# A change to a kernel

A Trainium2 kernel in raw Bass. Each change is traced through the code before it is run; then its result is given, and at the end why.

## The inputs

From the reference program:

~~~python
kernel_name = 'mk_prb_d1_jaxref_r4_6e888b'
~~~

The reference program's inputs, by name, type and shape:

~~~text
L0_attn_x: float32 [8, 1024, 256]
L0_attn_Wq: float32 [256, 256]
L0_attn_bq: float32 [256]
L0_attn_Wk: float32 [256, 256]
L0_attn_bk: float32 [256]
L0_attn_Wv: float32 [256, 256]
L0_attn_bv: float32 [256]
L0_attn_Wo: float32 [256, 256]
L0_attn_bo: float32 [256]
L0_ffn_Wg: float32 [256, 8]
L0_ffn_W1: float32 [8, 256, 352]
L0_ffn_W2: float32 [8, 256, 352]
L0_ffn_W3: float32 [8, 352, 256]
L0_ffn_Ws1: float32 [256, 704]
L0_ffn_Ws2: float32 [256, 704]
L0_ffn_Ws3: float32 [704, 256]
~~~

## The kernel

This version passes the check below. Parts that the changes do not touch are left out, as marked.

~~~python
from contextlib import ExitStack
import numpy as np
import concourse.bass as bass
from concourse import mybir
F32 = mybir.dt.float32
F32R = mybir.dt.float32r
I32 = mybir.dt.int32
ALU = mybir.AluOpType
ACT = mybir.ActivationFunctionType
AX = mybir.AxisListType
P = 128
NB, S, D = 8, 1024, 256
N = NB * S
NH, HD = 16, 16
NE, HE = 8, 352
HS = 2 * HE
HC = ((0, 128), (128, 128), (256, 96))
SC = ((0, 128), (128, 128), (256, 128), (384, 128), (512, 96), (608, 96))
NSC = len(SC)
GT = 512
NG = N // GT
NT = N // P
BT = 256
NBLK = (2 * N - NE) // BT + NE
NSLOT = NBLK * BT
NCMP = N // BT
NPAIR = NB * NH // 2
# ... lines 28 to 34 left out
PAIR_AT = (3, 6)
# ... lines 36 to 53 stand in the diff
        self.e, self.sem, self.seen = e, sem, {}
    def wait_ge(self, name, value):
# ... lines 56 to 73 stand in the diff
    part = "F"
    def run(self):
# ... lines 76 to 79 left out
        for half in range(2):
# ... lines 81 to 87 left out
        for half in range(2):
# ... lines 89 to 131 left out
            self.load_pair(2, i)
# ... lines 133 to 153 stand in the diff
                self.split_block(1, 0)
            if b < NBLK - 1:
                self.slot_columns(b + 1)
            self.block_up(b, 1)
            if b:
                self.block_down(b - 1)
            self.block_up(b, 2)
# ... lines 161 to 168 stand in the diff
        if s % 2 == 0:
            i = u = v = 0
            place = s - 1
            for c in ORDER:
# ... lines 173 to 176 left out
                elif c == "u":
                    if n < 32 * NPAIR:
                        self.max_unit(n)
                        n += 1
# ... lines 181 to 188 stand in the diff
                    v += 1
                else:
                    if c == "F":
# ... lines 192 to 199 stand in the diff
        if r < NE and kc == 1:
            self.pack_expert(r)
        if s < NBLK:
# ... lines 203 to 213 stand in the diff
        if at != self.part:
            return
# ... lines 216 to 235 stand in the diff
    def norm(self, g, half): pass
    def columns(self, g): pass
    def scale_bias(self): pass
    def pad(self, i): pass
# ... lines 240 to 243 left out
    def max_unit(self, n, bank=None): pass
    def max_rows(self, r, bank=None): pass
    def load_v(self, b, f): pass
    def load_pair(self, r, i): pass
    def begin_heads(self): pass
# ... lines 249 to 256 stand in the diff
    def shared_down(self, g, i): pass
    def shared_sum(self, g): pass
    def shared_store(self, g): pass
    def load_rows(self, g): pass
    def load_res(self, g): pass
# ... lines 262 to 268 stand in the diff
    def split_block(self, b, i): pass
# ... lines 270 to 276 stand in the diff
        self.free = [(5, None), (6, None), (7, None)]
# ... lines 278 to 280 left out
        bank, before = self.free.pop(0)
# ... lines 282 to 285 left out
    def max_unit(self, n, bank=None):
# ... lines 287 to 289 left out
    def max_rows(self, r, bank=None):
# ... lines 291 to 299 left out
    def shared(self, step, at):
        kind, g, i = step
        k = {"turn": 2 * g + i, "gate": NSC * g + i, "up": NSC * g + i, "down": 4 * g + i // 2}[kind]
        if at == "F" and (kind != "down" or i % 2 == 0):
            self.take(kind, k)
        if at == "E" and kind != "down" or at == "T" and kind == "down" and i % 2 == 1:
            self.give(kind, k)
# ... lines 307 to 310 left out
def build(nc, t, out):
    ctx = ExitStack()
    with ctx:
        sem = {n: ctx.enter_context(nc.semaphore("s_" + n)) for n in SEMS}
        def sbuf(stack, name, shape, dt=F32):
            return stack.enter_context(nc.sbuf_tensor(name, shape, dt))
        def dram(name, shape, dt=F32):
            return nc.dram_tensor(name, shape, dt).ap()
        ps = ctx.enter_context(nc.psum_tensor("ps", [P, 8, 512], F32))
        Xn = dram("Xn", [N, D])
        QKh = dram("QKh", [2 * D, N])
        QKl = dram("QKl", [2 * D, N])
        Vd = dram("Vd", [N, D])
        Alid = dram("Alid", [2, NH, 2, S])
# ... lines 325 to 334 stand in the diff
        xs_v = Xs.rearrange("(b j p) d -> b p j d", p=P, j=2)
        ys_v = Ys.rearrange("(b j p) d -> b p j d", p=P, j=2)
        ident = sbuf(ctx, "ident", [P, P])
        Wo = sbuf(ctx, "Wo", [P, 2, D])
        bor = sbuf(ctx, "bor", [P, D])
        Lg = sbuf(ctx, "Lg", [P, NT, NE])
# ... lines 341 to 348 stand in the diff
        mneg = sbuf(ctx, "mneg", [P, 2, 2, 2, 8])
        mT = sbuf(ctx, "mT", [32, 2, P], F32R)
# ... lines 351 to 354 left out
        VB = sbuf(ctx, "VB", [P, 8 * S])
        vb = VB[:, :].rearrange("p (b c n) -> p b c n", b=2, c=8)
        A = ExitStack()
# ... lines 358 to 363 left out
        nhalf = sbuf(A, "nhalf", [P, 4])
# ... lines 365 to 368 left out
        rstd = sbuf(A, "rstd", [P, 2, 4])
        xn = sbuf(A, "xn", [P, 3, 4, D])
        XH, XL = (sbuf(A, n, [P, 2, 2, GT], F32R) for n in ("XH", "XL"))
        qkH, qkL = (sbuf(A, n, [P, 2, 4, GT], F32R) for n in ("qkH", "qkL"))
        vs = sbuf(A, "vs", [P, 2, 4, D + NE])
# ... lines 374 to 390 stand in the diff
        rs = {n: sbuf(B, "r_" + n, [P, NT]) for n in ("m1", "m2", "r", "s")}
        cnt = {n: sbuf(B, "r_" + n, [P, NE]) for n in ("nb", "ia", "ib", "base")}
        cmpn = rt["t"][:, :, :].rearrange("p n e -> p (n e)")[:, 0:NE * NCMP].rearrange("p (e j) -> p e j", e=NE)
        cmpb = sbuf(B, "cmpb", [P, NBLK, NE])
        bex = sbuf(B, "bex", [P, NBLK])
# ... lines 396 to 404 stand in the diff
        WB = [sbuf(C, f"WB{i}", [P, 2 * RAW], F32R) for i in range(3)]
# ... lines 406 to 408 left out
        CH = OPS[:, 4096:5120].rearrange("p (b c n) -> p b c n", b=2, c=2)
        CL = OPS[:, 5120:6144].rearrange("p (b c n) -> p b c n", b=2, c=2)
# ... lines 411 to 417 stand in the diff
        def xslot(b):
# ... lines 419 to 432 left out
        def routing_over(w):
            w.wait_ge("rts", 2)
            w.wait_ge("rtw", 1)
            w.wait_ge("rtmm", 1)
        def attention_over(w):
# ... lines 438 to 450 stand in the diff
            def mm(self, o, l, r, start, stop):
                return self.e.matmul(o, l, r, start=start, stop=stop)
            def mm3(self, o, ks):
                n = 3 * len(ks)
                i = 0
                for lh, ll, rh, rl in ks:
                    for l, r in ((ll, rh), (lh, rl), (lh, rh)):
                        last = self.mm(o, l, r, i == 0, i == n - 1)
                        i += 1
                return last
            def turn(self, o, in_):
                return self.e.transpose(o, in_, ident[:, :])
            def columns(self, g):
# ... lines 464 to 469 left out
                for c in range(2):
                    for j in range(4):
                        last = self.turn(ps[:, b + c, j * P:(j + 1) * P], xn[:, g % 3, j, c * P:(c + 1) * P])
# ... lines 473 to 567 left out
                q.then_inc(sem["pv"], 1)
# ... lines 569 to 584 left out
                q.then_inc(sem["fxt"], 1)
# ... lines 586 to 599 left out
                self.mm3(ps[0:SC[m][1], bank, :], self.shared_ks(Ws2, m)).then_inc(sem["fu"], 1)
# ... lines 601 to 620 left out
                    q.then_inc(sem["fd"], 1)
            def slot_columns(self, b):
                k = b % 2
                self.w.wait_ge(f"xs{b % 4}", 16 * (b // 4 + 1))
                if b < 2:
                    self.w.wait_ge("exp", 16 * NPAIR)
                self.w.wait_ge("sch", b - 1)
                self.w.wait_ge("scl", b - 1)
                for c in range(2):
                    for j in range(2):
                        q = self.turn(ps[:, k, (2 * c + j) * P:(2 * c + j + 1) * P], xslot(b)[:, j, c * P:(c + 1) * P])
                q.then_inc(sem["sct"], 1)
# ... lines 633 to 635 left out
            def block_up(self, b, hc):
# ... lines 637 to 639 left out
                xh, xl = CH[:, b % 2, :, :], CL[:, b % 2, :, :]
                self.w.wait_ge("sch", b + 1)
                self.w.wait_ge("scl", b + 1)
                self.w.wait_ge("wslp", b + 1)
                self.w.wait_ge("wslv", 2 * b + 1)
                if n < 4:
# ... lines 646 to 659 stand in the diff
                        n, hn, a = 3 * b + hc, HC[hc][1], W3_AT + hc * D
                        self.w.wait_ge("hh", n + 1)
                        self.w.wait_ge("hl", n + 1)
                        ks.append((HH[0:hn, n % 8, j * P:(j + 1) * P], HL[0:hn, n % 8, j * P:(j + 1) * P],
# ... lines 664 to 669 stand in the diff
                self.e, self.w = e, Turn(e, sem)
# ... lines 671 to 730 left out
                    self.e.copy(accs[:, r % 2, :], ps[:, 4, :]).then_inc(sem["acc1"], 1)
# ... lines 732 to 738 left out
                self.e.copy(FH[:, c, :], ps[:, ring.bank("turn", 2 * g + c), :]).then_inc(sem["cfh"], 1)
# ... lines 740 to 745 left out
            def shared_down(self, g, i):
# ... lines 747 to 753 stand in the diff
                if b >= NBLK:
# ... lines 755 to 760 stand in the diff
            def slot_columns(self, b):
                k = b % 2
                attention_over(self.w)
                self.w.wait_ge("up", 3 * (b - 1))
                self.w.wait_ge("sct", b + 1)
                self.e.copy(CH[:, k, :, :], ps[:, k, :].rearrange("p (c n) -> p c n", c=2)).then_inc(sem["sch"], 1)
            def block_up(self, b, hc):
# ... lines 768 to 774 left out
                self.w.wait_ge("down", (n - 8) // 3 + 1)
                self.w.wait_ge("hf", n + 1)
# ... lines 777 to 790 stand in the diff
                self.e, self.w = e, Turn(e, sem)
# ... lines 792 to 797 left out
                q.then_inc(sem["st"], 1)
# ... lines 799 to 802 left out
                    q.then_inc(sem["ag"], 1)
                    self.w.wait_ge("ag", g + 1)
                    e.tensor_scalar(veps[:, k, :], mv[:, k, :, 1], EPS, None, ALU.add).then_inc(sem["ve"], 1)
# ... lines 806 to 809 left out
                                       ALU.mult, ALU.subtract).then_inc(sem["wspll"], 1)
                self.w.wait_ge("wsplh", 2)
                e.tensor_tensor(Wqk["l"][:, 1, :, :], Wst[:, 1, :, :], Wqk["h"][:, 1, :, :].bitcast(F32),
                                ALU.subtract).then_inc(sem["wspll"], 1)
                self.w.wait_ge("wsplh", 3)
                e.tensor_tensor(Wv["l"][:, :, :], Wvst[:, :, :], Wv["h"][:, :, :].bitcast(F32),
                                ALU.subtract).then_inc(sem["wspll"], 1)
            def scale_bias(self):
                self.w.wait_ge("c_w", 48)
                self.e.tensor_scalar(bqk[:, 0:2], bqk[:, 0:2], SCALE, None, ALU.mult).then_inc(sem["bq"], 1)
# ... lines 820 to 827 left out
                q.then_inc(sem["norm"], 1)
# ... lines 829 to 833 left out
                                     ALU.subtract).then_inc(sem["xl"], 1)
# ... lines 835 to 841 left out
                                            ).then_inc(sem["qkl"], 1)
            def max_unit(self, n, bank=None):
                e = self.e
                r, u = divmod(n, 32)
                hh, i, half, k2 = u % 2, u // 4, u // 2 % 2, r % 2
                bank = ring.bank("max", n) if bank is None else bank
                self.w.wait_ge("mxmm", n + 1)
                e.reduce_max(mx[:, k2, hh, i, half:half + 1], ps[:, bank, :], AX.X).then_inc(sem["mxred"], 1)
                if u == 31:
                    self.w.wait_ge("mxred", n + 1)
                    e.tensor_reduce(m16[:, k2, :, :], mx[:, k2, :, :, :], AX.X, ALU.max).then_inc(sem["m16"], 1)
                    self.w.wait_ge("mnh", r + 1)
                    e.scalar_tensor_tensor(mneg[:, k2, :, 1, :], m16[:, k2, :, :], -1.0, mneg[:, k2, :, 0, :],
                                           ALU.mult, ALU.subtract).then_inc(sem["mnl"], 1)
            def split_shared(self):
# ... lines 857 to 860 left out
                e.tensor_tensor(Ws1["l"][:, :, :], Wsst[:, 0, :, :], Ws1["h"][:, :, :].bitcast(F32), ALU.subtract
                                ).then_inc(sem["shl"], 1)
# ... lines 863 to 872 stand in the diff
                q.then_inc(sem["rt"], 1)
                self.done = self.w.seen.get("rt", 0) + 1
                self.w.wait_ge("rt", self.done)
# ... lines 876 to 886 left out
            def route_tokens(self):
# ... lines 888 to 900 left out
                                ).then_inc(sem["rtm"], 1)
# ... lines 902 to 954 left out
                                ).then_inc(sem["rtw"], 1)
# ... lines 956 to 961 left out
                for i, one_hot in enumerate((rt["o1"], rt["o2"])):
# ... lines 963 to 965 left out
                    chain(e.tensor_reduce(best[:, :], rt["t"][:, :, :], AX.X, ALU.add))
# ... lines 967 to 977 stand in the diff
                self.e.tensor_tensor(FL[:, c, :], ps[:, ring.bank("turn", 2 * g + c), :], FH[:, c, :].bitcast(F32),
                                     ALU.subtract).then_inc(sem["cfl"], 1)
# ... lines 980 to 983 left out
                                            ps[0:hn, ring.bank("gate", n), :], ALU.add, ALU.mult).then_inc(sem["fs"], 1)
# ... lines 985 to 989 left out
                self.e.tensor_tensor(HF[0:hn, g % 2, m, :], ps[0:hn, ring.bank("up", n), :], sgs[0:hn, n % 2, :],
                                     ALU.mult).then_inc(sem["fh"], 1)
            def split_block(self, b, i):
                if b >= NBLK or i == 0:
                    return
# ... lines 995 to 1000 stand in the diff
            def slot_columns(self, b):
                k = b % 2
                attention_over(self.w)
                self.w.wait_ge("up", 3 * (b - 1))
                self.w.wait_ge("sch", b + 1)
                self.e.tensor_tensor(CL[:, k, :, :], ps[:, k, :].rearrange("p (c n) -> p c n", c=2),
                                     CH[:, k, :, :].bitcast(F32), ALU.subtract).then_inc(sem["scl"], 1)
            def block_up(self, b, hc):
# ... lines 1009 to 1014 left out
                e.tensor_tensor(hfq[0:hn, k, :], ps[0:hn, bank, BT:2 * BT], sgq[0:hn, k, :], ALU.mult
                                ).then_inc(sem["hf"], 1)
                if b or hc:
                    self.split_block(b + 1, hc)
# ... lines 1019 to 1032 stand in the diff
            def begin(self):
                self.e.memset(nhalf[:, :], -0.5).then_inc(sem["nhalf"], 1)
                self.e.dma_start(Alid[:, :, :, :], t["c_alibi"]).then_inc(sem["c_ali"], 16)
# ... lines 1036 to 1041 left out
                    self.e.tensor_tensor(rstd[:, k, :], veps[:, k, :], nhalf[:, :], ALU.pow).then_inc(sem["rstd"], 1)
            def pad(self, i):
# ... lines 1044 to 1049 left out
                    e.memset(OPS[64 * i + 32:64 * i + 64, :].bitcast(F32), 1.0).then_inc(sem["pad"], 1)
                elif i == 2:
                    e.memset(VB[:, :], 0.0).then_inc(sem["pad"], 1)
                elif i == 3:
                    e.memset(vb.rearrange("p b c (h d) -> p (b c) h d", d=32)[:, :, :, HD:2 * HD], 1.0
                             ).then_inc(sem["pad"], 1)
# ... lines 1056 to 1060 left out
                e.tensor_copy(Lg[:, 4 * g:4 * g + 4, :], vs[:, k, :, D:D + NE]).then_inc(sem["lgc"], 1)
# ... lines 1062 to 1064 left out
                                ).then_inc(sem["vad"], 1)
# ... lines 1066 to 1069 left out
                self.e.dma_start(vst[:, :, :], v_rows[b, f]).then_inc(sem["vst"], 16)
# ... lines 1071 to 1074 left out
                                   vst[:, :, :].rearrange("p c (h d) -> p c h d", d=HD)).then_inc(sem["vcp"], 1)
            def begin_heads(self):
                e = self.e
# ... lines 1078 to 1090 stand in the diff
                e = self.e
                self.w.wait_ge("c_bor", 16)
                self.w.wait_ge("res", 16 * (g + 1))
                e.tensor_tensor(xres[:, :, :], xres[:, :, :],
                                bor[:, :].rearrange("p (u d) -> p u d", u=1).broadcast_to([P, 4, D]), ALU.add
                                ).then_inc(sem["xb"], 1)
                self.w.wait_ge("fy", 4 * g + 4)
                self.w.wait_ge("xb", g + 1)
                e.tensor_tensor(yr[:, :, :], yr[:, :, :], xres[:, :, :], ALU.add).then_inc(sem["ya"], 1)
            def pack_expert(self, x):
# ... lines 1101 to 1103 left out
                e.dma_start(d[:, 0:W2_AT].rearrange("p (c n) -> p c n", c=2), rows(w1)).then_inc(sem["wd"], 16)
                e.dma_start(d[:, W2_AT:W3_AT].rearrange("p (c n) -> p c n", c=2), rows(w2)).then_inc(sem["wd"], 16)
# ... lines 1106 to 1133 stand in the diff
                    e.indirect_dma_start(Xs[:, :], to, xr[:, 0, j, :], None).then_inc(sem["sc"], 16)
# ... lines 1135 to 1140 stand in the diff
                                          bass.IndirectOffsetOnAxis(ap=widx[:, b:b + 1], axis=0)
                                          ).then_inc(sem[f"wb{k}"], 16)
            def split_block(self, b, i):
                if b >= NBLK or i != 0:
# ... lines 1145 to 1175 stand in the diff
            def load_x(self, g):
                self.w.wait_ge("norm", 2 * (g - 3))
# ... lines 1178 to 1180 left out
                e.dma_start(ident[:, :], t["c_ident"]).then_inc(sem["c_ident"], 16)
                e.dma_start(bor[:, :], t["bo"].rearrange("(a n) -> a n", a=1).broadcast_to([P, D])
                            ).then_inc(sem["c_bor"], 16)
                self.load_x(0)
                e.dma_start(bqk[:, 0:2], t["bq"].rearrange("(m p) -> p m", p=P), allow_slow_non_contiguous=True
                            ).then_inc(sem["c_w"], 16)
                e.dma_start(bqk[:, 2:4], t["bk"].rearrange("(m p) -> p m", p=P), allow_slow_non_contiguous=True
                            ).then_inc(sem["c_w"], 16)
                e.dma_start(bvr[:, :], t["bv"].rearrange("(a n) -> a n", a=1).broadcast_to([P, D])
                            ).then_inc(sem["c_w"], 16)
# ... lines 1191 to 1193 left out
            def norm(self, g, half):
# ... lines 1195 to 1239 left out
            def split_shared(self):
                e = self.e
                projections_over(self.w)
                e.dma_start(Wsst[:, 0, :, :], rows(t["Ws1"])).then_inc(sem["c_sh"], 16)
                e.dma_start(Wsst[:, 1, :, :], rows(t["Ws2"])).then_inc(sem["c_sh"], 16)
                self.load_rows(0)
                e.dma_start(Ws3[:, 0:4, :], t["Ws3"][0:4 * P, :].rearrange("(m p) n -> p m n", p=P)).then_inc(sem["c_w3"], 16)
                e.dma_start(Ws3[0:96, 4:6, :], t["Ws3"][4 * P:HS, :].rearrange("(m p) n -> p m n", p=96)).then_inc(sem["c_w3"], 16)
# ... lines 1248 to 1304 stand in the diff
            Tensor(e).run()
# ... lines 1306 to 1317 left out
def constants():
    slopes = (1.0 / 2.0 ** (np.arange(NH, dtype=np.float32) / NH)).astype(np.float32)
    k = np.arange(S, dtype=np.float32) - (S - 1)
    alibi = np.stack([slopes[:, None] * k[None, :], slopes[:, None] * -k[None, :]]).astype(np.float32)
    first = (alibi.view(np.uint32) & np.uint32(0xFFFFF000)).view(np.float32)
    alibi = np.stack([first, alibi - first], axis=2)
    tri = np.triu(np.ones((P, P), np.float32), 1)
# ... lines 1325 to 1336 stand in the diff
          "L0_ffn_Ws3": "Ws3"}
# ... lines 1338 to 1351 left out
~~~

## The check

Each version is built for the chip and then run in the instruction-level simulator with its race detector on. The run must end, and the outputs must be finite and agree with the reference within bounds. A version can fail by a data race, a semaphore race, a deadlock, NaN or inf, wrong values, a read of memory that it has not written, or a refusal by the build. The simulator fills memory that was never written with NaN and refuses most reads of bytes that still belong to an earlier tile.

## Change 1, to the kernel above

~~~diff
--- before.py
+++ after.py
@@ -36,18 +36,22 @@
 V_AT = 10
 UNITS = (0, 2, 5, 7)
 ORDER = "SSuuFSSTuuEPPSSuuFSSTuuE"
-MAXU, NU = 6, 4
+MAXU = 6
 KMAX, KEXP = 52, 54
 NPT = 8
 SCAT_AT = 12
-STEPS, LEAD = 64, 3
+NSH = 12
+FIRST_D = 74
+ROUTE = 64
+COMBINE_AT = (5, 10, 16, 21)
 SEMS = (
-    "c_ident c_bor c_w1 c_w c_wo c_ali c_r c_sh c_w3 c_tok x0 x1 x2 x3 xn0 xn1 xn2 qh0 qh1 ql0 ql1 vs0 vs1 op0 op1 op2 "
-    "mx0 mx1 vst asd ox0 ox1 xf res os zero wd xg sc tabz tb tab wb0 wb1 wb2 xs0 xs1 xs2 xs3 ys0 ys1 so ga last "
+    "c_ident c_bor c_w1 c_w c_wo c_ali c_r c_sh c_w3 x0 x1 x2 x3 xn0 xn1 xn2 qh0 qh1 ql0 ql1 vs0 vs1 op0 op1 op2 "
+    "mx0 mx1 vst asd sdw asb ox0 ox1 xf res os zero wd xg sc wb0 wb1 wb2 xs0 xs1 xs2 xs3 ys0 ys1 pl0 pl1 po0 po1 "
+    "ga0 ga1 ga2 ga3 "
     "xt qkmm vmm mxmm mrt smm pv rtmm fxt fg fu fd sct up down "
     "wsplh xh qkh vev mnh mrev exp acc1 rte shh cfh th fy wsh sch sg hh yev "
-    "wspll bq st ag ve norm xl qkl mxred m16 mnl rcp rt rtm rtd rtw rts rtp rtc rtl shl cfl fs fh wslv scl hf hl s1 fin "
-    "nhalf rstd lgc vad pad vcp ones zmem amem nrm xb ya ptp wslp"
+    "wspll bq st ag ve norm xl qkl mxred m16 mnl rcp rt rtm rtd rtw rts rtp rtc shl cfl fs fh wslv scl hf hl lat lb s1 gf "
+    "nhalf rstd lgc vad pad vcp ones zmem nrm xb ya wslp"
 ).split()
 class Turn:
     def __init__(self, e, sem):
@@ -56,18 +60,21 @@
         if value > self.seen.get(name, 0):
             self.seen[name] = value
             self.e.wait_ge(self.sem[name], value)
+def up_steps(g):
+    return [("turn", g, c) for c in range(2)] + [(k, g, m) for m in range(NSC) for k in ("gate", "up")]
+def down_steps(g):
+    return [("down", g, i) for i in range(8)]
 def shared_steps():
-    at = {}
-    for b in range(NB):
-        todo = []
-        for g in (2 * b, 2 * b + 1):
-            todo += [("turn", g, c) for c in range(2)]
-            if g >= 2:
-                todo += [("down", g - 2, i) for i in range(8)]
-            for m in range(NSC):
-                todo += [("gate", g, m), ("up", g, m)]
-        for i, step in enumerate(todo):
-            at[STEPS * b + LEAD + i * (STEPS - LEAD) // len(todo)] = step
+    first = up_steps(0) + up_steps(1) + up_steps(2)[0:2]
+    rest = []
+    for g in range(2, NSH + 2):
+        rest += down_steps(g - 2)
+        if g < NSH:
+            rest += up_steps(g)[2:]
+            if g + 1 < NSH:
+                rest += up_steps(g + 1)[0:2]
+    at = {2 + i * (FIRST_D - 2) // len(first): x for i, x in enumerate(first)}
+    at.update({FIRST_D + i * (512 - FIRST_D) // len(rest): x for i, x in enumerate(rest)})
     return at
 SHARED_AT = shared_steps()
 class Order:
@@ -133,21 +140,15 @@
         self.split_shared()
         for s in range(8 * NPAIR + 2):
             n = self.attention(s, n)
-        self.heads(NPAIR - 1)
         for b in range(3):
             self.gather_weights(b)
             self.load_slots(b)
-        for g in (NG - 2, NG - 1):
-            self.load_res(g)
-            for i in range(8):
-                for at in "FTE":
-                    self.shared(("down", g, i), at)
-            self.shared_sum(g)
-            self.shared_store(g)
-            if g == NG - 2:
-                self.slot_columns(0)
-                for i in range(3):
-                    self.split_block(0, i)
+        for i in range(3):
+            self.split_block(0, i)
+        self.slot_columns(0)
+        for i in range(1, 4):
+            self.heads(NPAIR - 1, i)
+        self.shared_store(NSH - 1)
         for b in range(NBLK):
             self.block_up(b, 0)
             if b == 0:
@@ -161,8 +162,23 @@
             if b + 3 < NBLK:
                 self.gather_weights(b + 3)
                 self.load_slots(b + 3)
+            if b == NBLK - 1:
+                self.load_rows(NSH)
         self.block_down(NBLK - 1)
-        self.last_tiles()
+        self.begin_tail()
+        for g in range(2):
+            self.load_part(g)
+        q = 0
+        for g in range(NSH, NG):
+            for i, step in enumerate(up_steps(g) + down_steps(g)):
+                for at in "FTE":
+                    self.shared(step, at)
+                if i in COMBINE_AT:
+                    e = COMBINE_AT.index(i) + 3 * (g - NSH)
+                    self.combine(q, e if i < COMBINE_AT[-1] else g)
+                    if i < COMBINE_AT[-1] and e + 2 < NSH:
+                        self.load_part(e + 2)
+                    q += 1
         self.end()
     def attention(self, s, n):
         r, kc = divmod(s, 8)
@@ -181,8 +197,6 @@
                     u += 1
                     if u == MAXU and kc == 4 and r + 1 < NPAIR:
                         self.max_rows(r + 1)
-                    if u == NU and kc == 2 and r >= 1:
-                        self.heads(r - 1)
                 elif c == "P":
                     if s >= 2:
                         self.values(*divmod(s - 2 + v, 8))
@@ -192,8 +206,8 @@
                         place += 1
                     if place in SHARED_AT:
                         self.shared(SHARED_AT[place], c)
-            if kc == 0 and r >= 1:
-                self.sums(r - 1)
+            if r >= 1:
+                self.heads(r - 1, kc // 2)
         if kc == 0 and r >= 1 and r + 2 < NPAIR:
             for i in range(4):
                 self.load_pair(r + 2, i)
@@ -203,11 +217,9 @@
             self.clear_slots(s)
         if kc % 2 == 1 and SCAT_AT <= r < SCAT_AT + NG:
             self.scatter_tile(4 * (r - SCAT_AT) + kc // 2)
-        if kc == 7 and r == SCAT_AT + NG + 1:
-            self.load_table()
         if kc == 5 and r % 8 in (2, 3) and r < NPAIR - 8:
             self.load_v(r // 8 + 1, r % 8 - 2)
-        if s < STEPS:
+        if s < ROUTE:
             self.route(s)
         return n
     def shared(self, step, at):
@@ -216,20 +228,20 @@
         kind, g, i = step
         if kind == "turn":
             self.shared_turn(g, i)
-            if i == 0 and g >= 2:
-                self.load_res(g - 2)
-            if i == 1 and g + 1 < NG:
+            if i == 1 and g + 1 < NG and g + 1 != NSH:
                 self.load_rows(g + 1)
         elif kind == "gate":
             self.shared_gate(g, i)
-            if i == 1 and g >= 2:
-                self.shared_sum(g - 2)
-            if i == 4 and g >= 2:
-                self.shared_store(g - 2)
         elif kind == "up":
             self.shared_up(g, i)
         else:
+            if i == 0 and 0 < g < NSH:
+                self.shared_store(g - 1)
+            if i == 0:
+                self.load_res(g)
             self.shared_down(g, i)
+            if i == 7 and g < NSH:
+                self.shared_sum(g)
     def begin(self): pass
     def stats(self, g, half): pass
     def split_weights(self): pass
@@ -249,8 +261,7 @@
     def split_shared(self): pass
     def scores(self, r, kc, hh, half): pass
     def values(self, r, kc): pass
-    def sums(self, r): pass
-    def heads(self, r): pass
+    def heads(self, r, i): pass
     def shared_turn(self, g, c): pass
     def shared_gate(self, g, m): pass
     def shared_up(self, g, m): pass
@@ -262,7 +273,6 @@
     def pack_expert(self, e): pass
     def clear_slots(self, s): pass
     def scatter_tile(self, i): pass
-    def load_table(self): pass
     def route(self, i): pass
     def gather_weights(self, b): pass
     def load_slots(self, b): pass
@@ -270,7 +280,9 @@
     def slot_columns(self, b): pass
     def block_up(self, b, hc): pass
     def block_down(self, b): pass
-    def last_tiles(self): pass
+    def begin_tail(self): pass
+    def load_part(self, g): pass
+    def combine(self, q, g): pass
     def end(self): pass
 class Ring(Order):
     def __init__(self):
@@ -325,10 +337,11 @@
         Wd = dram("Wd", [NE * P, RAW])
         Xs = dram("Xs", [NSLOT, D])
         Ys = dram("Ys", [NSLOT, D])
-        Tab = dram("Tab", [NSLOT, 2], I32)
+        Part = dram("Part", [NSH * GT, D])
+        Sd = dram("Sd", [2, 4 * GT])
         x_v = t["x"].rearrange("b s d -> (b s) d").rearrange("(g j p) d -> g p j d", p=P, j=4)
-        out_rows = out.rearrange("b s d -> (b s) d")
-        out_v = out_rows.rearrange("(g j p) d -> g p j d", p=P, j=4)
+        out_v = out.rearrange("b s d -> (b s) d").rearrange("(g j p) d -> g p j d", p=P, j=4)
+        part_v = Part.rearrange("(g j p) d -> g p j d", p=P, j=4)
         xn_v = Xn.rearrange("(g j p) d -> g p j d", p=P, j=4)
         v_v = Vd.rearrange("(g j p) n -> g p j n", p=P, j=4)
         v_rows = Vd.rearrange("(b f c p) n -> b f p c n", p=P, c=4, f=2)
@@ -341,8 +354,6 @@
         prob = sbuf(ctx, "prob", [P, 2, NT])
         slot = sbuf(ctx, "slot", [P, 2, NT], I32)
         widx = sbuf(ctx, "widx", [P, NBLK], I32)
-        tsrc = sbuf(ctx, "tsrc", [P, NT, 2, 2], I32)
-        tab = sbuf(ctx, "tab", [P, 2 * NBLK, 2], I32)
         vst = sbuf(ctx, "vst", [P, 4, D])
         mx = sbuf(ctx, "mx", [P, 2, 2, 8, 2])
         m16 = sbuf(ctx, "m16", [P, 2, 2, 8])
@@ -374,17 +385,16 @@
         A.close()
         B = ExitStack()
         pts = sbuf(B, "pts", [P, NPT, S])
-        accs = sbuf(B, "accs", [P, 2, GT])
-        asum = sbuf(B, "asum", [P, GT])
-        OT = [sbuf(B, "OT0", [P, 2, S])]
         zero = sbuf(B, "zero", [P, D])
-        Ws1, Ws2 = ({k: sbuf(B, f"Ws{i}{k}", [P, 2, HS], F32R) for k in ("h", "l")} for i in (1, 2))
         sgs = sbuf(B, "sgs", [P, 2, GT])
         FH, FL = (sbuf(B, n, [P, 2, GT], F32R) for n in ("FH", "FL"))
+        HF = sbuf(B, "HF", [P, 2, NSC, GT])
+        Wsst = HF[:, :, :, :].rearrange("p b m n -> p (b m n)")[:, 0:4 * HS].rearrange("p (i c n) -> p i c n", i=2, c=2)
+        sbuf(B, "spare", [P, 384])
         U = ExitStack()
-        OT.append(sbuf(U, "OT1", [P, 2, S]))
         yr = sbuf(U, "yr", [P, 4, D])
         xres = sbuf(U, "xres", [P, 4, D])
+        OT1 = sbuf(U, "OT1", [P, 2, S])
         U.close()
         rt = {n: sbuf(B, "r_" + n, [P, NT, NE]) for n in ("eq", "o1", "o2", "t", "pa", "pb")}
         rt["rk"] = rt["eq"]
@@ -396,9 +406,12 @@
         tri = sbuf(B, "tri", [P, P])
         onesm = sbuf(B, "onesm", [P, P])
         crow = sbuf(B, "crow", [P, 8 + NCMP + NBLK + 1])
+        OT = [sbuf(B, "OT0", [P, 2, S]), OT1]
+        accs = sbuf(B, "accs", [P, 2, GT])
+        asum = sbuf(B, "asum", [P, GT])
+        sq = sbuf(B, "sq", [P, HD])
+        Ws1, Ws2 = ({k: sbuf(B, f"Ws{i}{k}", [P, 2, HS], F32R) for k in ("h", "l")} for i in (1, 2))
         Ws3 = sbuf(B, "Ws3", [P, NSC, D])
-        HF = sbuf(B, "HF", [P, 2, NSC, GT])
-        Wsst = HF[:, :, :, :].rearrange("p b m n -> p (b m n)")[:, 0:4 * HS].rearrange("p (i c n) -> p i c n", i=2, c=2)
         B.close()
         C = ExitStack()
         WR = [sbuf(C, f"WR{i}", [P, RAW]) for i in range(3)]
@@ -411,7 +424,8 @@
         sgq = VB[:, 0:1024].rearrange("p (b n) -> p b n", b=4)
         hfq = VB[:, 1024:2048].rearrange("p (b n) -> p b n", b=4)
         ye = VB[:, 2048:3072].rearrange("p (b j d) -> p b j d", b=2, j=2)
-        gath = VB[:, 3072:4096].rearrange("p (c j d) -> p c j d", c=2, j=2)
+        gath = VB[:, 3072:5120].rearrange("p (j c d) -> p j c d", j=4, c=2)
+        prt = VB[:, 5120:7168].rearrange("p (b j d) -> p b j d", b=2, j=4)
         ring = Ring()
         def pt(n):
             return pts[:, n % NPT, :]
@@ -438,13 +452,18 @@
             w.wait_ge("smm", 16 * NPAIR)
             w.wait_ge("mxmm", 32 * NPAIR)
             w.wait_ge("pv", 8 * NPAIR)
-            w.wait_ge("ox0", 32 * NPAIR)
-            w.wait_ge("ox1", 32 * NPAIR)
-            w.wait_ge("fu", NSC * NG)
-            w.wait_ge("fh", NSC * NG)
-            w.wait_ge("fd", 4 * (NG - 2))
+            w.wait_ge("fu", NSC * NSH)
+            w.wait_ge("fh", NSC * NSH)
+            w.wait_ge("fd", 4 * NSH)
             w.wait_ge("zero", 16 * NBLK)
             w.wait_ge("wd", 80 * NE)
+        def sums_over(w):
+            w.wait_ge("ya", NSH)
+            w.wait_ge("os", 16 * NSH)
+        def routed_over(w):
+            w.wait_ge("down", NBLK)
+            w.wait_ge("wslp", NBLK)
+            w.wait_ge("wslv", 2 * NBLK)
         class Tensor(Order):
             def __init__(self, e):
                 self.e, self.w = e, Turn(e, sem)
@@ -646,14 +665,16 @@
                     self.w.wait_ge("exp", 16 * NPAIR)
                     self.w.wait_ge("acc1", NPAIR)
                     self.w.wait_ge("mxred", 32 * NPAIR)
-                    self.w.wait_ge("fy", 4 * NG)
+                    self.w.wait_ge("cfl", 2 * NSH)
+                    self.w.wait_ge("fh", NSC * NSH)
+                    self.w.wait_ge("fy", 4 * NSH)
                 self.w.wait_ge("hf", n - 3)
                 self.mm3(ps[0:hn, bank, 0:BT], self.operands(xh, xl, wt, h0, hn))
                 self.mm3(ps[0:hn, bank, BT:2 * BT], self.operands(xh, xl, wt, W2_AT + h0, hn)).then_inc(sem["up"], 1)
             def block_down(self, b):
                 bank, wt = 6 + b % 2, WB[b % 3]
                 self.w.wait_ge("wslv", 2 * b + 2)
-                self.w.wait_ge("yev", 2 * (b - 1))
+                self.w.wait_ge("yev", b - 1)
                 for j in range(2):
                     ks = []
                     for hc in range(3):
@@ -664,6 +685,9 @@
                                    wt[0:hn, a:a + D], wt[0:hn, RAW + a:RAW + a + D]))
                     q = self.mm3(ps[:, bank, j * D:(j + 1) * D], ks)
                 q.then_inc(sem["down"], 1)
+            def begin_tail(self):
+                self.w.wait_ge("hf", 3 * NBLK)
+                self.w.wait_ge("yev", NBLK)
         class Scalar(Order):
             part = "T"
             def __init__(self, e):
@@ -747,7 +771,10 @@
                 j, half = divmod(i, 2)
                 if half == 1:
                     routing_over(self.w)
-                    self.w.wait_ge("os", 16 * g)
+                    if g <= NSH:
+                        self.w.wait_ge("os", 16 * g)
+                    else:
+                        self.w.wait_ge("lat", g - NSH)
                     self.w.wait_ge("fd", 4 * g + j + 1)
                     self.e.copy(yr[:, j, :], ps[:, ring.bank("down", 4 * g + j), 0:D]).then_inc(sem["fy"], 1)
             def split_block(self, b, i):
@@ -755,6 +782,8 @@
                     return
                 lo, hi = PIECES[i]
                 attention_over(self.w)
+                if b == 2:
+                    sums_over(self.w)
                 self.w.wait_ge(f"wb{b % 3}", 16 * (b // 3 + 1))
                 self.w.wait_ge("down", b - 2)
                 self.e.copy(WB[b % 3][:, lo:hi], WR[b % 3][:, lo:hi]).then_inc(sem["wsh"], 1)
@@ -777,14 +806,11 @@
                 self.e.copy(HH[0:hn, s, :], hfq[0:hn, k, :]).then_inc(sem["hh"], 1)
             def block_down(self, b):
                 k, bank = b % 2, 6 + b % 2
-                self.w.wait_ge("tab", 16)
                 self.w.wait_ge(f"ys{k}", 16 * (b // 2))
-                self.w.wait_ge("so", 32 * (b - 1))
                 self.w.wait_ge("down", b + 1)
-                for j in range(2):
-                    i = 2 * b + j
-                    self.e.activation(ye[:, k, j, :], ps[:, bank, j * D:(j + 1) * D], ACT.Copy,
-                                      scale=tab[:, i, 1:2].bitcast(F32)).then_inc(sem["yev"], 1)
+                self.e.copy(ye[:, k, :, :].rearrange("p j d -> p (j d)"), ps[:, bank, :]).then_inc(sem["yev"], 1)
+            def begin_tail(self):
+                routed_over(self.w)
         class Vector(Order):
             part = "E"
             def __init__(self, e):
@@ -863,10 +889,10 @@
                 self.w.wait_ge("shh", 2)
                 e.scalar_tensor_tensor(Ws2["l"][:, :, :], Wsst[:, 1, :, :], 0.5, Ws2["h"][:, :, :].bitcast(F32),
                                        ALU.mult, ALU.subtract).then_inc(sem["shl"], 1)
-            def heads(self, r):
-                self.w.wait_ge("amem", 1)
-                self.w.wait_ge("asd", 64 * (r + 1))
-                self.e.reciprocal(asum[:, :], asum[:, :]).then_inc(sem["rcp"], 1)
+            def heads(self, r, i):
+                if i == 1:
+                    self.w.wait_ge("asd", 64 * (r + 1))
+                    self.e.reciprocal(sq[:, :], sq[:, :]).then_inc(sem["rcp"], 1)
             def route(self, i):
                 next(self.routing, None)
             def chain(self, q):
@@ -967,11 +993,6 @@
                     yield
                     e.tensor_copy(slot[:, i, :], best[:, :]).then_inc(sem["rts"], 1)
                     yield
-                w.wait_ge("rts", 2)
-                w.wait_ge("c_tok", 16)
-                for i in range(2):
-                    e.tensor_scalar(tsrc[:, NT - 2:NT, i, 0], slot[:, i, NT - 2:NT], BT - 1, N - BT,
-                                    ALU.bitwise_and, ALU.bitwise_or).then_inc(sem["rtl"], 1)
             def shared_turn(self, g, c):
                 self.w.wait_ge("fu", NSC * g)
                 self.w.wait_ge("cfh", 2 * g + c + 1)
@@ -995,6 +1016,8 @@
                 lo, hi = PIECES[i]
                 wt = WB[b % 3]
                 attention_over(self.w)
+                if b == 2:
+                    sums_over(self.w)
                 self.w.wait_ge("wsh", 3 * b + i + 1)
                 self.e.tensor_tensor(wt[:, RAW + lo:RAW + hi], WR[b % 3][:, lo:hi], wt[:, lo:hi].bitcast(F32),
                                      ALU.subtract).then_inc(sem["wslv"], 1)
@@ -1019,14 +1042,32 @@
                 self.w.wait_ge("hh", n + 1)
                 e.tensor_tensor(HL[0:hn, s, :], hfq[0:hn, k, :], HH[0:hn, s, :].bitcast(F32),
                                 ALU.subtract).then_inc(sem["hl"], 1)
-            def last_tiles(self):
-                e = self.e
-                self.w.wait_ge("ya", NG)
-                self.w.wait_ge("os", 16 * NG)
-                self.w.wait_ge("ga", 64)
-                e.tensor_tensor(gath[:, 0, :, :], gath[:, 0, :, :], gath[:, 1, :, :], ALU.add).then_inc(sem["s1"], 1)
-                self.w.wait_ge("s1", 1)
-                e.tensor_tensor(yr[:, 2:4, :], yr[:, 2:4, :], gath[:, 0, :, :], ALU.add).then_inc(sem["fin"], 1)
+            def begin_tail(self):
+                routed_over(self.w)
+            def combine(self, q, g):
+                e = self.e
+                if g < NSH:
+                    y = prt[:, g % 2, :, :]
+                    self.w.wait_ge(f"pl{g % 2}", 16 * (g // 2 + 1))
+                else:
+                    y = xres[:, :, :]
+                    self.w.wait_ge("res", 16 * (g + 1))
+                    self.w.wait_ge("fy", 4 * g + 4)
+                    e.tensor_tensor(y, y, yr[:, :, :], ALU.add).then_inc(sem["lat"], 1)
+                    self.w.wait_ge("lat", g - NSH + 1)
+                    e.tensor_tensor(y, y, bor[:, :].rearrange("p (u d) -> p u d", u=1).broadcast_to([P, 4, D]), ALU.add
+                                    ).then_inc(sem["lb"], 1)
+                    self.w.wait_ge("lb", g - NSH + 1)
+                for j in range(4):
+                    i = 4 * g + j
+                    self.w.wait_ge(f"ga{j}", 32 * (q + 1))
+                    e.scalar_tensor_tensor(y[:, j, :], gath[:, j, 0, :], prob[:, 0, i:i + 1], y[:, j, :],
+                                           ALU.mult, ALU.add).then_inc(sem["s1"], 1)
+                for j in range(4):
+                    i = 4 * g + j
+                    self.w.wait_ge("s1", 4 * q + j + 1)
+                    e.scalar_tensor_tensor(y[:, j, :], gath[:, j, 1, :], prob[:, 1, i:i + 1], y[:, j, :],
+                                           ALU.mult, ALU.add).then_inc(sem["gf"], 1)
         class Pool(Order):
             def __init__(self, e):
                 self.e, self.w = e, Turn(e, sem)
@@ -1078,13 +1119,13 @@
                 projections_over(self.w)
                 e.dma_start(tri[:, :], t["c_tri"]).then_inc(sem["c_r"], 16)
                 e.dma_start(crow[:, :], t["c_row"]).then_inc(sem["c_r"], 16)
-                e.dma_start(Tab[:, :], t["c_tab"]).then_inc(sem["tabz"], 16)
-                e.dma_start(tsrc[:, :, :, :], t["c_tok"]).then_inc(sem["c_tok"], 16)
                 e.memset(onesm[:, :], 1.0).then_inc(sem["ones"], 1)
                 e.memset(zero[:, :], 0.0).then_inc(sem["zmem"], 1)
-                e.memset(asum[:, :], 1.0).then_inc(sem["amem"], 1)
-            def heads(self, r):
-                self.w.wait_ge("rcp", r + 1)
+                e.memset(asum[:, :], 1.0).then_inc(sem["zmem"], 1)
+            def heads(self, r, i):
+                if i != 3:
+                    return
+                self.w.wait_ge("asb", 64 * (r + 1))
                 self.e.tensor_tensor(accs[:, r % 2, :], accs[:, r % 2, :], asum[:, :], ALU.mult
                                      ).then_inc(sem["nrm"], 1)
             def shared_sum(self, g):
@@ -1106,28 +1147,18 @@
                 e.dma_start(d[:, W3_AT:W3_AT + 2 * D].rearrange("p (c n) -> p c n", c=2), rows(w3[0:2 * P, :])
                             ).then_inc(sem["wd"], 16)
                 e.dma_start(d[0:96, W3_AT + 2 * D:RAW], w3[2 * P:HE, :]).then_inc(sem["wd"], 16)
-                self.w.wait_ge("zmem", 1)
+                self.w.wait_ge("zmem", 2)
                 e.dma_start(d[96:P, W3_AT + 2 * D:RAW], zero[0:32, :]).then_inc(sem["wd"], 16)
             def clear_slots(self, b):
-                self.w.wait_ge("zmem", 1)
+                self.w.wait_ge("zmem", 2)
                 self.e.dma_start(Xs[b * BT:(b + 1) * BT, :].rearrange("(p j) d -> p j d", p=P),
                                  zero[:, :].rearrange("p (u d) -> p u d", u=1).broadcast_to([P, 2, D])
                                  ).then_inc(sem["zero"], 16)
             def scatter_tile(self, i):
                 e = self.e
                 g, j = divmod(i, 4)
-                if i == 0:
-                    self.w.wait_ge("c_tok", 16)
-                    self.w.wait_ge("rtp", 1)
-                    self.w.wait_ge("rtl", 2)
-                    self.w.wait_ge("tabz", 16)
-                    self.w.wait_ge("zero", 16 * NBLK)
-                    for c in range(2):
-                        e.tensor_copy(tsrc[:, :, c, 1].bitcast(F32), prob[:, c, :]).then_inc(sem["ptp"], 1)
-                    self.w.wait_ge("ptp", 2)
-                for c in range(2):
-                    to = bass.IndirectOffsetOnAxis(ap=slot[:, c, i:i + 1], axis=0)
-                    e.indirect_dma_start(Tab[:, :], to, tsrc[:, i, c, :], None).then_inc(sem["tb"], 16)
+                self.w.wait_ge("rts", 2)
+                self.w.wait_ge("zero", 16 * NBLK)
                 self.w.wait_ge("xg", 16 * (g + 1))
                 for c in range(2):
                     to = bass.IndirectOffsetOnAxis(ap=slot[:, c, i:i + 1], axis=0)
@@ -1135,6 +1166,7 @@
             def gather_weights(self, b):
                 k = b % 3
                 attention_over(self.w)
+                self.w.wait_ge("rtw", 1)
                 self.w.wait_ge("wslp", b - 2)
                 self.w.wait_ge("wslv", 2 * (b - 2))
                 self.e.indirect_dma_start(WR[k][:, :], None, Wd[:, :],
@@ -1145,31 +1177,26 @@
                     return
                 lo, hi = PIECES[0]
                 wt = WB[b % 3]
+                if b == 2:
+                    sums_over(self.w)
                 self.w.wait_ge("wsh", 3 * b + 1)
                 self.e.tensor_tensor(wt[:, RAW + lo:RAW + hi], WR[b % 3][:, lo:hi], wt[:, lo:hi].bitcast(F32),
                                      ALU.subtract).then_inc(sem["wslp"], 1)
             def block_up(self, b, hc):
                 if b or hc:
                     self.split_block(b + 1, hc)
-            def block_down(self, b):
-                k = b % 2
-                self.w.wait_ge("tab", 16)
-                self.w.wait_ge("os", 16 * NG)
-                self.w.wait_ge("so", 32 * b)
-                for j in range(2):
-                    self.w.wait_ge("yev", 2 * b + j + 1)
-                    self.e.indirect_dma_start(
-                        out_rows, bass.IndirectOffsetOnAxis(ap=tab[:, 2 * b + j, 0:1], axis=0),
-                        ye[:, k, j, :], None, compute_op=ALU.add).then_inc(sem["so"], 16)
-            def last_tiles(self):
+            def combine(self, q, g):
                 self.w.wait_ge("ys0", 16 * ((NBLK + 1) // 2))
                 self.w.wait_ge("ys1", 16 * (NBLK // 2))
-                for j in range(2):
+                self.w.wait_ge("pv", 8 * NPAIR)
+                self.w.wait_ge("rtp", 1)
+                for j in range(4):
+                    i = 4 * g + j
+                    self.w.wait_ge("gf", 4 * (q - 1) + j + 1)
                     for c in range(2):
-                        i = NT - 2 + j
-                        self.e.indirect_dma_start(gath[:, c, j, :], None, Ys[:, :],
+                        self.e.indirect_dma_start(gath[:, j, c, :], None, Ys[:, :],
                                                   bass.IndirectOffsetOnAxis(ap=slot[:, c, i:i + 1], axis=0)
-                                                  ).then_inc(sem["ga"], 16)
+                                                  ).then_inc(sem[f"ga{j}"], 16)
         class Sync(Order):
             def __init__(self, e):
                 self.e, self.w = e, Turn(e, sem)
@@ -1248,57 +1275,82 @@
             def load_rows(self, g):
                 for k in range(3):
                     self.w.wait_ge(f"xn{k}", 16 * len(range(k, NG, 3)))
+                if g == NSH:
+                    self.w.wait_ge("sct", NBLK)
                 self.w.wait_ge("fxt", 2 * g)
                 self.e.dma_start(xr[:, 1, :, :], xn_v[g]).then_inc(sem["xf"], 16)
             def load_res(self, g):
                 routing_over(self.w)
-                self.w.wait_ge("ya", g)
+                if g <= NSH:
+                    self.w.wait_ge("ya", g)
+                else:
+                    self.w.wait_ge("os", 16 * g)
                 self.e.dma_start(xres[:, :, :], x_v[g]).then_inc(sem["res"], 16)
-            def sums(self, r):
+            def heads(self, r, i):
+                e = self.e
+                b, j = divmod(r, NH // 2)
                 k = r % 2
-                self.w.wait_ge("amem", 1)
-                self.w.wait_ge("nrm", r)
-                self.w.wait_ge("acc1", r + 1)
-                for q in range(4):
-                    self.e.dma_start(asum[32 * q:32 * q + HD, :], accs[32 * q + HD:32 * q + 2 * HD, k, :]
-                                     ).then_inc(sem["asd"], 16)
-            def heads(self, r):
-                b, j = divmod(r, NH // 2)
-                if b % 2 == 1:
-                    routing_over(self.w)
-                self.w.wait_ge("fd", 8 * (b - 1))
-                self.w.wait_ge("nrm", r + 1)
-                for q in range(4):
-                    hh, half = divmod(q, 2)
-                    p0 = 32 * (j % 4) + HD * hh
-                    self.e.dma_start(OT[b % 2][p0:p0 + HD, j // 4, half * GT:(half + 1) * GT],
-                                     accs[32 * q:32 * q + HD, r % 2, :]).then_inc(sem[f"ox{r % 2}"], 16)
+                if i == 0:
+                    self.w.wait_ge("sdw", 16 * r)
+                    self.w.wait_ge("acc1", r + 1)
+                    for q in range(4):
+                        e.dma_start(sq[32 * q:32 * q + 32, :], accs[32 * q + HD:32 * q + HD + 1, k, :]
+                                    ).then_inc(sem["asd"], 16)
+                elif i == 1:
+                    self.w.wait_ge("asb", 64 * (r - 1))
+                    self.w.wait_ge("rcp", r + 1)
+                    e.dma_start(Sd[k].rearrange("(p n) -> p n", p=P), sq[:, :]).then_inc(sem["sdw"], 16)
+                elif i == 2:
+                    self.w.wait_ge("zmem", 2)
+                    self.w.wait_ge("nrm", r)
+                    self.w.wait_ge("sdw", 16 * (r + 1))
+                    for q in range(4):
+                        e.dma_start(asum[32 * q:32 * q + HD, :],
+                                    Sd[k, q * GT:(q + 1) * GT].rearrange("(a n) -> a n", a=1).broadcast_to([HD, GT])
+                                    ).then_inc(sem["asb"], 16)
+                else:
+                    if b % 2 == 1:
+                        routing_over(self.w)
+                    self.w.wait_ge("fd", 8 * (b - 1))
+                    self.w.wait_ge("nrm", r + 1)
+                    for q in range(4):
+                        hh, half = divmod(q, 2)
+                        p0 = 32 * (j % 4) + HD * hh
+                        e.dma_start(OT[b % 2][p0:p0 + HD, j // 4, half * GT:(half + 1) * GT],
+                                    accs[32 * q:32 * q + HD, k, :]).then_inc(sem[f"ox{k}"], 16)
             def shared_store(self, g):
                 self.w.wait_ge("ya", g + 1)
-                self.e.dma_start(out_v[g], yr[:, :, :]).then_inc(sem["os"], 16)
+                self.e.dma_start(part_v[g], yr[:, :, :]).then_inc(sem["os"], 16)
             def scatter_tile(self, i):
                 if i % 4 == 0:
                     self.w.wait_ge("sc", 32 * i)
                     self.e.dma_start(xr[:, 0, :, :], xn_v[i // 4]).then_inc(sem["xg"], 16)
-            def load_table(self):
-                self.w.wait_ge("tb", 32 * NT)
-                self.e.dma_start(tab[:, :, :], Tab.rearrange("(i p) c -> p i c", p=P),
-                                 allow_slow_non_contiguous=True).then_inc(sem["tab"], 16)
             def load_slots(self, b):
                 self.w.wait_ge("sc", 32 * NT)
-                self.w.wait_ge("fxt", 2 * NG)
+                self.w.wait_ge("fxt", 2 * NSH)
                 self.w.wait_ge("sct", b - 3)
                 self.e.dma_start(xslot(b), xs_v[b]).then_inc(sem[f"xs{b % 4}"], 16)
             def block_down(self, b):
                 k = b % 2
-                self.w.wait_ge("yev", 2 * b + 2)
+                self.w.wait_ge("yev", b + 1)
                 self.e.dma_start(ys_v[b], ye[:, k, :, :]).then_inc(sem[f"ys{k}"], 16)
-            def last_tiles(self):
-                self.w.wait_ge("fin", 1)
-                self.w.wait_ge("so", 32 * NBLK)
-                self.e.dma_start(out_v[NG - 1][:, 2:4, :], yr[:, 2:4, :]).then_inc(sem["last"], 16)
+            def load_part(self, g):
+                self.w.wait_ge("pv", 8 * NPAIR)
+                self.w.wait_ge("os", 16 * NSH)
+                self.w.wait_ge(f"po{g % 2}", 16 * (g // 2))
+                self.e.dma_start(prt[:, g % 2, :, :], part_v[g]).then_inc(sem[f"pl{g % 2}"], 16)
+            def begin_tail(self):
+                routed_over(self.w)
+            def combine(self, q, g):
+                self.w.wait_ge("gf", 4 * q + 4)
+                if g < NSH:
+                    self.e.dma_start(out_v[g], prt[:, g % 2, :, :]).then_inc(sem[f"po{g % 2}"], 16)
+                else:
+                    self.e.dma_start(out_v[g], xres[:, :, :]).then_inc(sem["os"], 16)
             def end(self):
-                self.w.wait_ge("last", 16)
+                self.w.wait_ge("os", 16 * NG)
+                self.w.wait_ge("po0", 16 * NSH // 2)
+                self.w.wait_ge("po1", 16 * NSH // 2)
         block = ctx.enter_context(nc.Block())
         @block.tensor
         def _(e):
@@ -1325,12 +1377,7 @@
     row = np.concatenate([8.0 - np.arange(8), float(BT) * np.arange(NCMP), np.arange(NBLK), [0.0]]).astype(np.float32)
     row = np.tile(row[None, :], (P, 1))
     row[:, -1] = np.arange(P)
-    tab = np.zeros((NSLOT, 2), np.int32)
-    tab[:, 0] = N - BT + np.arange(NSLOT) % BT
-    tok = np.zeros((P, NT, 2, 2), np.int32)
-    tok[:, :, :, 0] = (P * np.arange(NT)[None, :] + np.arange(P)[:, None])[:, :, None]
-    return {"c_ident": np.eye(P, dtype=np.float32), "c_alibi": alibi, "c_tri": tri, "c_row": row, "c_tab": tab,
-            "c_tok": tok}
+    return {"c_ident": np.eye(P, dtype=np.float32), "c_alibi": alibi, "c_tri": tri, "c_row": row}
 _NAMES = {"L0_attn_x": "x", "L0_attn_Wq": "Wq", "L0_attn_bq": "bq", "L0_attn_Wk": "Wk", "L0_attn_bk": "bk",
           "L0_attn_Wv": "Wv", "L0_attn_bv": "bv", "L0_attn_Wo": "Wo", "L0_attn_bo": "bo", "L0_ffn_Wg": "Wg",
           "L0_ffn_W1": "W1", "L0_ffn_W2": "W2", "L0_ffn_W3": "W3", "L0_ffn_Ws1": "Ws1", "L0_ffn_Ws2": "Ws2",
~~~

### Trace

1. Hunks in order.
- Constants: NU, STEPS and LEAD go; NSH=12, FIRST_D=74, ROUTE=64 and COMBINE_AT arrive. SEMS gains sdw, asb, pl/po, ga0–3, lat, lb, gf and loses the table names.
- `shared_steps`: one stretched list over 512 places, groups 0..11 only.
- `run`: groups 12..15 move to a tail after the expert blocks, with `combine`.
- `attention`: `sums`+`heads` become `heads(r - 1, kc // 2)` in four parts.
- `shared`: load_res, sum and store move onto the down steps.
- Buffers: Tab, tsrc and tab go; Part and Sd (DRAM), sq, prt and spare come; scope B is reordered.
- Over-waits: `attention_over` loses ox0/ox1; `sums_over` and `routed_over` are new.
- Tensor, Scalar, Vector, Pool and Sync: head normalisation through Sd, unscaled ye, gathers weighted by prob, tail stores.

2. Scope overlap. Does C destroy what the tail needs? With RAW = 704+704+768 = 2176, WR is 26112 bytes and WB 52224, so the two end at 78336. In B: pts 0–32768, zero to 33792, sgs to 37888, FH/FL to 46080, HF to 70656, spare to 72192, yr to 76288, xres to 80384, OT1 to 88576. OT0, Ws1, Ws2 and Ws3 come after the routing buffers, whose printed part already spans over 16384 bytes. The tail's weights, OT0 and OT1 therefore sit above 78336. WB2 covers yr and part of xres, which `if b == 2:` / `sums_over(self.w)` orders. Reuse in the tail is ordered by `routed_over`. No overlap fault among these names.

3. Tail counters. The combines run e=0..11 plus groups 12..15, so q=0..15. Gather slot j waits `4 * (q - 1) + j + 1` on gf; ga{j} reaches 32(q+1) before Vector reads. The prt slot waits po{g%2} at 16*(g//2), the store two groups back. os ends at 16*12+16*4 = 256 = 16*NG, and po0/po1 at 96 each. These counts agree.

4. Tail yr/xres: the g=13 copy waits `lat` 1, set by the group-12 add that reads yr. load_res(13) waits os 208, after the group-12 store. load_rows(12) waits sct NBLK, because the slots were loaded only after fxt 2*NSH, which suggests they share xr; the xslot line is left out. Ordered.

5. Head parts. Sync part 0 writes sq, Vector inverts at part 1 (`asd` 64(r+1)), Sync stores and broadcasts, Pool multiplies at part 3 (`asb` 64(r+1)), then Sync copies accs to OT. sq rewriting waits sdw 16r, and asum rewriting waits nrm r. The data chain is complete for one pair. heads(63,0) comes at s=512, and the rest after the loop.

6. The new risk is Sync's wait in part 3: `self.w.wait_ge("fd", 8 * (b - 1))`. fd counts 4 per group (`4 * g + j + 1` in the yr copy). For batch b this asks for the downs of groups 0..2b-3. Does the new schedule keep up? The list `rest` has 22 entries per group for g=2..10, 20 for g=11, then 8 and 8: 198+20+16 = 234. Spacing is 438/234 = 1.87 places, so two groups take about 82 places while a batch takes 64.

7. Place against s: `place = s - 1`, stepped at each of two F's per even s, so step s handles about s and s+1.
- b=2: heads(16,3) at s = 8*17+6 = 142 needs fd 8. Group 1's last down is index 29, place 74+54 = 128. Already issued.
- b=3: heads(24,3) at s=206 needs fd 16. Group 3 ends at index 73, place 74+136 = 210. Sync stalls here; Vector's next dependence on Sync, heads(25,1), comes at the end of s=210, after that place. The bank for the last pair of down steps is taken at place 208, and store(2) was issued at place 197. This one can clear.
- b=4: heads(32,3) is at r=33, kc=6, s=270, and needs fd 24, the downs through group 5. Group 5 is index 110..117: places 74+205 = 279 to 74+219 = 293.

8. Can Tensor reach place 293 while Sync stands at s=270? Vector at s=274 calls heads(33,1): `self.w.wait_ge("asd", 64 * (r + 1))` = 64*34. Those increments come from Sync's heads(33,0) at s=272, behind the stalled wait. Vector therefore stops at s=274 and performs no later max_unit. Tensor's max units take banks from a ring of three (`[(5, None), (6, None), (7, None)]`) that Vector's reductions must free. Eight units per even step are issued, so Tensor stops soon after s=274, well before 293.

9. Is there another way round? Suppose Tensor did reach group 5. Scalar's copy of yr for g=5 waits `os` 16*5, the stores of groups 0..4. store(4) is issued by Sync at the first down of group 5, place 279, also behind the stalled wait. The first down bank of group 5 could not be freed, and four downs need banks from a ring of three. This is an independent closing of the same cycle. Sync is one in-order stream here, so nothing later on it can be issued early.

10. Does any cached wait skip it? `Turn.wait_ge` skips only values already waited for; Sync's earlier part-3 wait was 16 for b=3, so 24 is really issued. The previous schedule finished groups 2b-2 and 2b-1 inside batch b, so the same wait was met; the stretched list is what outruns it. Batch 5 (s=334 against place 375), batch 6 (398 against 457) and batch 7 (462 against 510) are worse.

11. Weighing: the memory layout, the tail counts and the gather reuse close. The cycle is Sync on fd 24, Tensor on op0 3328 at pair 36's first max unit (its load_pair comes at s=272, behind Sync's stalled wait), back to Sync; Vector on asd 2176 waits on Sync too. It follows from program order alone and holds on every schedule, at pair 32, long before any output is compared. The forecast is a deadlock.

Verdict before the run: it deadlocks (chance of passing: 5 in 100).

### Result

The version deadlocked.

~~~text
DeadlockException: Deadlock detected!
simulate(): machine quiescent with 19 timeline(s) still parked — deadlock:
  core 0 I-21475: parked on SemWait { wait: SyncWait { sync_type: semaphore, id: 128, ant_name: Some("s_asd"), wait_mode: sem_ge_imm, wait_value: Some(2176), wait_reg: None }, receive_overhead_ns: 7 }
  core 0 I-27726: parked on SemWait { wait: SyncWait { sync_type: semaphore, id: 162, ant_name: Some("s_smm"), wait_mode: sem_ge_imm, wait_value: Some(554), wait_reg: None }, receive_overhead_ns: 8 }
  core 0 I-31633: parked on SemWait { wait: SyncWait { sync_type: semaphore, id: 130, ant_name: Some("s_asb"), wait_mode: sem_ge_imm, wait_value: Some(2176), wait_reg: None }, receive_overhead_ns: 35 }
[cut]
~~~

## Trying a fix

Steps 6 to 8 found it. The parked s_asd wait for 2176 = 64*34 is Vector's `heads(33, 1)`, behind Sync's fd 24 wait. The 512-place stretch in `shared_steps` set it off; a repair must place each batch's downs before its `OT` buffer is reused.

~~~diff
--- before.py
+++ after.py
@@ -75,5 +75,5 @@
                 rest += up_steps(g + 1)[0:2]
     at = {2 + i * (FIRST_D - 2) // len(first): x for i, x in enumerate(first)}
-    at.update({FIRST_D + i * (512 - FIRST_D) // len(rest): x for i, x in enumerate(rest)})
+    at.update({FIRST_D + i * 3 // 2: x for i, x in enumerate(rest)})
     return at
 SHARED_AT = shared_steps()
~~~

Groups 1, 3, 5, 7, 9 and 11 now end at places 117, 183, 249, 315, 381 and 423, before Sync needs them at s=142, 206, 270, 334, 398 and 462. Group 10 starts at 401, after `heads(47, 3)` at s=390, so no early down waits on `OT`. The 234 places stay distinct and end below 512. The main risk is a second fault in the expert blocks or the tail, which the failed run never reached; the printed counts there agree. Chance of passing: 77 in 100.

The patched version passed the check.

The run confirms that the deadlock is gone and that no second fault shows in the expert blocks or the tail; the patched version was not run on a chip. The patch cures the cycle by moving issue places, with no wait removed or added. It gives up the even spread to place 512: loop downs end at 423, and the later steps of the attention loop carry no shared work.

## Why change 1 failed

The deciding rule comes from the code: an in-order stream must not wait for work whose producers depend on its own later instructions. Before the change, the `STEPS` schedule gave each batch after the first the downs of the two groups of the batch before it, so every `OT` buffer was read before its next use.

The Trainium skill's hang page lists unsatisfiable semaphore waits as a kernel-level hang, so a chip would stall too; not run.

The trace in hindsight. The forecast was right, and steps 6 to 8 decided it: `fd` 24 wanted at s=270, with group 5's downs at places 279 to 293. The printed messages name `asd`, `smm` and `asb`; Sync's wait on `fd` and Tensor's wait on `op0` 3328 follow from the code, and the passing patch, which moves only the places, agrees. The count of 234 entries and the late places 375, 457 and 510 for batches 5 to 7 hold on recount. The result agrees with step 7's finding that b=3 clears, since the stop came at pair 33's `asd`.

Step 4's shared xr rested on the left-out `xslot` line, and step 2 did not place OPS, whose declaration is left out; the patched version has the same lines. Step 9's second closing, `os` 16*5 behind the stalled Sync, is no separate run result; the patched version moves group 5's first down to place 239, ahead of s=270.

To carry over. When a change moves interleaved work to other steps, recompute the step at which each wait on that work falls and the place of the last increment it needs; a wait that precedes its producer can close a cycle through in-order streams.
